# A change to a kernel

A Trainium2 kernel in raw Bass. Each change is traced through the code before it is run; then its result is given, and at the end why.

## The inputs

The reference program's inputs, by name, type and shape:

~~~text
x: float32 [1, 1024, 128]
ctx_768: float32 [1, 6404, 96]
L0_xattn_Wq: float32 [128, 128]
L0_xattn_bq: float32 [128]
L0_xattn_Wk: float32 [96, 128]
L0_xattn_bk: float32 [128]
L0_xattn_Wv: float32 [96, 128]
L0_xattn_bv: float32 [128]
L0_ffn_Wg: float32 [8, 128]
L0_ffn_ln_scale: float32 [8, 128]
L0_ffn_ln_bias: float32 [8, 128]
L0_ffn_W1: float32 [8, 128, 32]
L0_ffn_b1: float32 [8, 32]
L0_ffn_W2: float32 [8, 32, 128]
L0_ffn_b2: float32 [8, 128]
L1_xattn_Wq: float32 [128, 512]
L1_xattn_Wk: float32 [96, 512]
L1_xattn_Wv: float32 [96, 512]
L1_xattn_Wo: float32 [512, 128]
L1_xattn_bo: float32 [128]
L1_ffn_gw: float32 [128, 32]
L1_ffn_gb: float32 [32]
L1_ffn_w1: float32 [32, 128, 64]
L1_ffn_b1: float32 [32, 64]
L1_ffn_w3: float32 [32, 128, 64]
L1_ffn_b3: float32 [32, 64]
L1_ffn_w2: float32 [32, 64, 128]
L1_ffn_b2: float32 [32, 128]
L1_ffn_sw1: float32 [128, 128]
L1_ffn_sb1: float32 [128]
L1_ffn_sw3: float32 [128, 128]
L1_ffn_sb3: float32 [128]
L1_ffn_sw2: float32 [128, 128]
L1_ffn_sb2: float32 [128]
~~~

## The kernel

This version passes the check below. Parts that the changes do not touch are left out, as marked.

~~~python
from contextlib import ExitStack
import concourse.bass as bass
from concourse import mybir
F32 = mybir.dt.float32
F32R = mybir.dt.float32r
BF16 = mybir.dt.bfloat16
U32 = mybir.dt.uint32
ALU = mybir.AluOpType
ACT = mybir.ActivationFunctionType
AX = mybir.AxisListType.X
P = 128
TOK = 1024
TT = TOK // P
HALF = TOK // 2
D = 128
KEYS = 6404
CD = 96
KT = 126
TILES = 51
CH = 3
CHUNKS = TILES // CH
CK = CH * KT
PADDED = TILES * KT
PAD_AT = KEYS - (TILES - 1) * KT
HEADS = 8
HD = 64
# ... lines 27 to 29 left out
E1, H1 = 32, 64
G1 = E1 * H1 // P
GROUPS, TOPK = 8, 4
EPS = 1e-5
PAD_SCORE = -1e30
PAIR_W = 3 * P + 2
BANKS_S = 5
B_KEYS = 2
PAIRS = ((3, 4), (5, 6))
B_MAX = 3
B_AUX, B_ACC = 5, 7
FIRST_PAIRS, FIRST_KP = ((0, 1), (2, 3), (6, 7)), 4
EARLY = (3, 6, 9)
B_LOGITS, B_HIDDEN, B_SPREAD, B_MASK = 0, (1, 2, 3, 6), (5, 1, 2, 3), (7, 0)
GT = 4
GROUPS_H = -(-TILES // GT)
RING = 16
AHEAD = RING - 1
STEPS = TT // 2
PROBS = 2 * GT
LAST_ROWS = KEYS - (TILES - 1) * KT
def group_tiles(c):
    return min(GT, TILES - c * GT)
def rows_of(t):
    return LAST_ROWS if t == TILES - 1 else KT
def block_tiles(b):
    return range(b * GT, b * GT + group_tiles(b))
def projected_in(h, b):
    group = GROUPS_H * h + b + AHEAD
    return group if group < GROUPS_H * HEADS else None
def group_parts(g):
    n = group_tiles(g % GROUPS_H)
    return (0, slice(0, 2)), (1, slice(2, n))
def score_bank(t, half):
    return (2 * (t % GT) + half) % BANKS_S
def adds_to(h, t):
    return TILES * h + max(t, 1)
def key_bank(g):
    return FIRST_KP + g % 2 if g < EARLY[0] else FIRST_KP
def steps_in(h, b):
    group = GROUPS_H * h + b + AHEAD - 1
    if group >= GROUPS_H * HEADS:
        return [], [], []
    steps = [group * STEPS + i for i in range(STEPS)]
    middle = [GROUPS_H * STEPS + b] if h == 0 and b < STEPS else []
    return steps[:2], middle, steps[2:]
def by_vector(h, t):
    return h == HEADS - 1 or t % GT == GT - 1
def vector_done(h, t):
    before = h * (TILES // GT)
    return before + (max(t, 1) if h == HEADS - 1 else (t + 1) // GT)
def vector_adds(h, t):
    before = h * (TILES // GT)
    return before + (max(t, 1) if h == HEADS - 1 else t // GT + 1)
def build_program(nc, x, ctx_rows, ctx_t, a_wq, a_bq, a_wkt, a_bk, a_wv, a_bv,
# ... lines 85 to 88 left out
    with ExitStack() as ctx:
        def sb(name, shape, dt=F32):
            return ctx.enter_context(nc.sbuf_tensor(name, shape, dt))
        def sem(name):
            return ctx.enter_context(nc.semaphore(name))
        def sems(name, n):
            return [sem(f"{name}{i}") for i in range(n)]
        v_dram = nc.dram_tensor("v_scratch", [TILES, KT, HEADS * HD], F32, kind="Internal").ap()
        ps = ctx.enter_context(nc.psum_tensor("ps", [P, 8, HALF], F32))
        ident = sb("ident", [P, P])
        neg_ident = sb("neg_ident", [P, P])
        ones = sb("ones", [P, P])
        iota = sb("iota", [P, E1])
# ... lines 102 to 128 left out
        in_x, in_a, in_wv, in_f0, in_c, in_f1 = (sem(f"in_{n}") for n in ("x", "a", "wv", "f0", "c", "f1"))
# ... lines 130 to 146 left out
        PE_BIAS, PE_LOGITS, PE_HIDDEN, PE_MASK, PE_SPREAD, PE_OUT = 1, 2, (3, 4, 6, 7), 5, 8, 12
# ... lines 148 to 159 left out
        g_step, g_logits, g_exp, g_cw, g_cwt, g_cwtsb, g_spread_ready, g_store = (
            sem(f"g_{n}") for n in ("step", "logits", "exp", "cw", "cwt", "cwtsb", "spread_ready", "store"))
        g_xs, g_whi, g_wlo = sem("g_xs"), sem("g_whi"), sem("g_wlo")
        g_w13 = sems("g_w13", 2)
        g_w, g_u, g_silu, g_h, g_gate, g_hg, g_y, g_fin = (
            sems(f"g_{n}", 2) for n in ("w", "u", "silu", "h", "gate", "hg", "y", "fin"))
        top8 = sb("top8", [P, TT, 8])
        idx8 = sb("idx8", [P, TT, 8], U32)
        idxf8 = sb("idxf8", [P, TT, 8])
        mask_t = v_mem[0:E0, 5 * TOK:6 * TOK]
        hid0 = v_mem[:, 3 * TOK:5 * TOK].rearrange("p (g t) -> p g t", g=G0)
        used = [0]
        def over_ctx(*shape):
            n, at = 1, used[0]
            for m in shape:
                n *= m
            used[0] += n
            flat = ctx_mem[:, at:at + n]
            return flat.rearrange("p (a b) -> p a b", a=shape[0]) if len(shape) == 2 else flat
        gl, gp, cw = over_ctx(TT, E1), over_ctx(TT, E1), over_ctx(TT, E1)
        gm, gs = over_ctx(TT), over_ctx(TT)
        pmax, pmin, qmax, qmin, keep = (over_ctx(TT, GROUPS) for _ in range(5))
        cw_t, cw_r = over_ctx(TOK)[0:E1, :], over_ctx(TOK)[0:E1, :]
        x3_t, ranks = over_ctx(TOK), over_ctx(TT * TOPK * E1)
        pair_w = sb("pair_w", [P, 2, PAIR_W])
        with ExitStack() as first:
            def sb_a(name, shape, dt=F32):
                return first.enter_context(nc.sbuf_tensor(name, shape, dt))
            keys_hl = sb_a("keys_hl", [P, TILES, 2, KT], F32R)
            kslot = sb_a("kslot", [P, CH, 2, KT], F32R)
# ... lines 190 to 221 left out
        with ExitStack() as second:
            def sb_b(name, shape, dt=F32):
                return second.enter_context(nc.sbuf_tensor(name, shape, dt))
# ... lines 225 to 230 left out
        psums_v = xn[0:KT, :, :].rearrange("p t d -> p (t d)").rearrange("p (a b) -> p a b", a=2)
        k_full = probs[HD:P, 0:2, 0:GT * KT].rearrange("p b (n k) -> p b n k", k=KT)
        with ExitStack() as third:
            def sb_c(name, shape, dt=F32):
                return third.enter_context(nc.sbuf_tensor(name, shape, dt))
            parts = sb_c("parts", [P, 2 * TOK + 8 * P], F32R)
            cw_b = sb_c("cw_b", [E1, TOK], BF16)
            cw_3 = sb_c("cw_3", [3 * E1, TOK], BF16)
            silu = sb_c("silu", [P, 2, HALF])
            hgate = sb_c("hgate", [P, 2, HALF])
            gw = sb_c("gw", [P, E1])
            gb = sb_c("gb", [P, E1])
            b2_1 = sb_c("b2_1", [E1, D])
            sb2 = sb_c("sb2", [P, 1])
            spread1 = sb_c("spread1", [3 * E1, G1, P], BF16)
        x_hi, x_lo = parts[:, 0:TOK], parts[:, TOK:2 * TOK]
        w_parts = parts[:, 2 * TOK:2 * TOK + 8 * P].rearrange("p (s a c) -> p s a c", s=2, a=2)
        block = ctx.enter_context(nc.Block())
        crow_v = ctx_rows.rearrange("(n p) c -> n p c", p=KT)
        v_dram_v = v_dram.rearrange("n p (h d) -> h p n d", h=HEADS)
        def f32(ap):
            return ap.bitcast(F32)
        def halves(ap):
            return ap.rearrange("p (a b) -> p a b", a=2)
        def cols(half):
            return slice(half * HALF, (half + 1) * HALF)
        def context_lo(eng, q):
            part = slice(q * CHUNKS, (q + 1) * CHUNKS)
            eng.wait_ge(a_chi, q + 1)
            eng.tensor_tensor(keys_hl[0:CD, part, 1, :], ctx_f.rearrange("p (n k) -> p n k", k=KT)[:, part, :],
                              f32(keys_hl[0:CD, part, 0, :]), ALU.subtract).then_inc(a_clo, 1)
        def flat(ap):
            return ap.rearrange("p a b -> p (a b)")
        def tile_cols(t):
            return slice(t * P, (t + 1) * P)
        @block.sync
        def _(sp):
            sp.dma_start(x_tok[:, :, :], x.rearrange("(t p) d -> p t d", p=P)).then_inc(in_x, 16)
            sp.dma_start(ident[:, :], ident_in).then_inc(in_id, 16)
            for dst, src in ((wq0[:, :], a_wq), (bq0[:, :], a_bq), (wkt0[:, 0:CD], a_wkt), (wkt0[:, CD:CD + 1], a_bk),
                             (wv0[0:CD, 0:D], a_wv), (wv0[CD:CD + 1, 0:D], a_bv)):
                sp.dma_start(dst, src).then_inc(in_a, 16)
            for q in range(CH):
                part = slice(q * CHUNKS * KT, (q + 1) * CHUNKS * KT)
                sp.dma_start(ctx_f[:, part], ctx_t[:, part]).then_inc(in_ctx[q], 16)
            sp.dma_start(wv1_f, c_wv_in).then_inc(in_wv, 16)
            for dst, src in ((w1_in, f0_w1), (sc0, f0_scale), (bi0, f0_bias), (wgt, f0_wgt), (b1_0, f0_b1),
# ... lines 278 to 297 left out
            with sp.Fori(0, CHUNKS - 1) as g:
                k1 = sp.snap(g + 1)
                for j in range(CH):
                    sp.wait_ge(a_lo[j], k1)
                    sp.dma_start(vslot[:, j, 0:CD],
                                 crow_v[bass.ds(g * CH + CH + j, 1)].rearrange("a p c -> p (a c)")).then_inc(a_cslot[j], 16)
            for j in range(CH):
                sp.wait_ge(a_vout[j], 16 * CHUNKS)
# ... lines 306 to 311 left out
                sp.wait_ge(c_kp, GROUPS_H * (h - 1))
                sp.dma_start(wk1[:, h % 2, :], c_wk_in[h]).then_inc(c_wk[h % 2], 16)
                sp.wait_ge(c_attended, TILES * (h - 1))
                sp.dma_start(v_tiles[:, h % 2], v_dram_v[h]).then_inc(c_vload[h % 2], 16)
            sp.wait_ge(c_scored, 2 * TILES * HEADS)
            for dst, src in ((gw[:, :], f1_gw), (gb[:, :], f1_gb), (b2_1[:, :], f1_b2),
                             (sb2[:, :], f1_sb2), (spread1[:, :, :], spread1_in)):
                sp.dma_start(dst, src).then_inc(in_f1, 16)
            def load_up(m, split, s):
                sp.wait_ge(g_wlo, split)
                sp.dma_start(pair_w[:, s, 0:2 * P],
                             f1_pairs[bass.ds(m, 1), :, 0:2 * P].rearrange("a p c -> p (a c)")).then_inc(g_w13[s], 16)
            def load_down(m, used, s):
                for half in range(2):
                    sp.wait_ge(g_y[half], used)
                sp.dma_start(pair_w[:, s, 2 * P:PAIR_W],
                             f1_pairs[bass.ds(m, 1), :, 2 * P:PAIR_W].rearrange("a p c -> p (a c)")).then_inc(g_w[s], 16)
            for s in range(2):
                load_up(2 + s, 1 + s, s)
# ... lines 331 to 338 left out
            for half in range(2):
                sp.wait_ge(g_fin[half], 1)
                sp.dma_start(out_t[:, cols(half)], x3_t[:, cols(half)]).then_inc(g_store, 16)
            sp.wait_ge(g_store, 32)
        @block.gpsimd
        def _(pool):
# ... lines 345 to 368 left out
            with pool.Fori(0, CHUNKS) as g:
                vkeys = pool.snap(g + (CHUNKS + 1))
                k1 = pool.snap(g + 1)
                for j in range(CH):
                    pool.wait_ge(a_vkeys[j], vkeys)
                    pool.wait_ge(a_lo[(j - 1) % CH], k1 if j else g)
                    pool.tensor_tensor(rows_lo[:, j, :], vslot[:, j, 0:CD + 1], f32(rows_hi[:, j, :]),
                                       ALU.subtract).then_inc(a_lo[j], 1)
            pool.wait_ge(attended[CH - 1], CHUNKS)
            pool.memset(f32(q_low[0:HD, :, :]), 0.0).then_inc(q_zero, 1)
            for g in range(AHEAD):
# ... lines 380 to 382 left out
                if g == EARLY[-1]:
                    pool.wait_ge(ln_out, 3 * TT)
                    pool.wait_ge(in_c, 48)
                    pool.tensor_tensor(x_tok[:, :, :], x_tok[:, :, :], bo1[:, :].unsqueeze(1).to_broadcast([P, TT, D]),
                                       ALU.add).then_inc(c_bo, 1)
                    pool.wait_ge(c_bo, 1)
                if g == AHEAD - 1:
# ... lines 390 to 398 left out
                pool.tensor_tensor(ring[HD:P, g, 0:n, 1, :], k_full[:, g % 2, 0:n, :], f32(ring[HD:P, g, 0:n, 0, :]),
                                   ALU.subtract).then_inc(c_klo_first, 1)
            for h in range(HEADS):
                sums = psums[:, h % 2, :]
# ... lines 403 to 421 left out
            def w_lo(m1, s):
                pool.wait_ge(g_whi, m1)
                pool.tensor_tensor(w_parts[:, s, 1, :], pair_w[:, s, 0:2 * P], f32(w_parts[:, s, 0, :]),
                                   ALU.subtract).then_inc(g_wlo, 1)
# ... lines 426 to 432 left out
        def _(act):
            def std_of(n, twice=False):
                act.wait_ge(ln_var, n + 1)
                if twice:
                    act.activation(std[:, :], mean_var[:, :, 1], ACT.Sqrt, bias=eps2_col[:, :],
                                   scale=1.0 + EPS).then_inc(ln_std, 1)
                else:
                    act.activation(std[:, :], mean_var[:, :, 1], ACT.Sqrt, bias=eps_col[:, :]).then_inc(ln_std, 1)
            def turned(n, dst):
                act.wait_ge(tr_psum, 2 * n + 1)
                act.copy(dst[:, 0:HALF], ps[:, 6, :]).then_inc(tr_act, 1)
# ... lines 444 to 457 left out
            def v_keys(n, j):
                act.copy(kslot[0:CD, j, :, :].rearrange("p a k -> p (a k)"),
                         f32(keys_hl[0:CD, bass.ds(n, 1), :, :]).rearrange("p n a k -> p (n a k)")
                         ).then_inc(a_vkeys[j], 1)
            def v_evac(j, k1, sixteen_k):
                act.wait_ge(a_vproj[j], k1)
                act.wait_ge(a_vout[j], sixteen_k)
                act.copy(v_stage[:, j, :], ps[0:KT, 4 + j, :]).then_inc(a_vevac[j], 1)
# ... lines 466 to 478 left out
            def exp0(jj, kv, kp):
                act.wait_ge(a_padd[jj], kp)
                act.wait_ge(a_plo0[jj], kp)
                for half in range(2):
                    u = 2 * jj + half
                    act.wait_ge(scored[u], kv)
                    act.activation(probs0[:, jj, cols(half)], ps[0:KT, u, :], ACT.Exp, scale=float(D) ** -0.5)
            def exp0_hi(jj, kv, kp):
                for half in range(2):
                    u = 2 * jj + half
                    act.wait_ge((a_av0, attended)[half][(jj - 1) % CH], kv if jj else kp)
                    act.activation(p_hi[:, cols(half)], ps[0:KT, u, :], ACT.Exp,
                                   scale=float(D) ** -0.5).then_inc(exped[u], 1)
            def exp_tiles(k, k1, k2):
                exp0(1, k1, k)
                exp0_hi(0, k1, k)
                exp0(2, k1, k)
                exp0_hi(1, k1, k)
                if k2 is not None:
                    exp0(0, k2, k1)
                exp0_hi(2, k1, k)
# ... lines 500 to 505 left out
            def k_first(g):
                n = group_tiles(g % GROUPS_H)
                act.wait_ge(c_kp, g + 1)
                act.copy(ring[:, g, 0:n, 0, :],
                         ps[:, key_bank(g), 0:n * KT].rearrange("p (n k) -> p n k", k=KT)).then_inc(c_khi, 1)
                if g >= 2:
                    act.wait_ge(c_klo_first, g - 1)
                act.copy(k_full[:, g % 2, 0:n, :],
                         ps[HD:P, key_bank(g), 0:n * KT].rearrange("p (n k) -> p n k", k=KT)).then_inc(c_kfull, 1)
# ... lines 515 to 538 left out
            def q_hi(h, half, bank):
                act.wait_ge(c_qproj, 2 * h + half + 1)
                act.copy(q_heads[:, h % 3, cols(half)], ps[:, bank, :]).then_inc(c_qhi, 1)
            def q_rows(h):
                act.wait_ge(c_qhi, 2 * h + 2)
                if h >= 3:
                    act.wait_ge(c_scored, 2 * TILES * (h - 2))
                act.copy(q_low[HD:P, h % 3, :], f32(q_heads[0:HD, h % 3, :])).then_inc(c_qlow, 1)
            def k_hi_parts(g, bank):
                act.wait_ge(c_kp, g + 1)
                for part, tiles in group_parts(g):
                    for half in range(2):
                        ins = act.copy(ring[half * HD:(half + 1) * HD, g % RING, tiles, 0, :],
                                       ps[part * HD:(part + 1) * HD, bank, 0:(tiles.stop - tiles.start) * KT]
                                       .rearrange("p (n k) -> p n k", k=KT))
                ins.then_inc(c_khi, 1)
            def acc_out(h):
                act.wait_ge(c_attended, TILES * (h + 1))
                if h:
                    act.wait_ge(c_out, 2 * h)
                act.copy(acc_raw[:, :], ps[:, B_ACC, :]).then_inc(c_acc, 1)
            for half in range(2):
                q_hi(0, half, FIRST_PAIRS[2][half])
# ... lines 562 to 598 left out
            def w_hi(s, loads, last_up):
                act.wait_ge(g_w13[s], loads)
                if last_up is not None:
                    act.wait_ge(g_u[1], last_up)
                act.copy(w_parts[:, s, 0, :], pair_w[:, s, 0:2 * P]).then_inc(g_whi, 1)
            act.wait_ge(tr_act, 4)
            act.wait_ge(tr_dve, 4)
            act.copy(x_hi, xn_t[:, :]).then_inc(g_xs, 1)
            for s in range(2):
                w_hi(s, 16, None)
            act.wait_ge(g_exp, 1)
            act.activation(gp, gp, ACT.Exp).then_inc(g_exp, 1)
            turned(4, x3_t)
            def act_item(m, s, half, m1, loads):
                if half == 0:
                    act.wait_ge(g_w[s], loads)
                act.wait_ge(g_u[half], m1)
                if not (isinstance(m, int) and m == 0):
                    act.wait_ge(g_h[half], m)
                act.activation(silu[:, half, :], ps[:, half, :], ACT.Silu,
                               bias=pair_w[:, s, 3 * P:3 * P + 1]).then_inc(g_silu[half], 1)
            for half in range(2):
                act_item(0, 0, half, 1, 16)
            w_hi(0, 32, 1)
            act.wait_ge(g_cwt, 1)
            act.copy(halves(cw_t), ps[0:E1, 4:6, :]).then_inc(g_cwtsb, 1)
            def act_pairs(i, last):
                m = [act.snap(2 * i + n) for n in (1, 2, 3)]
                loads = [act.snap(16 * i + n) for n in (16, 32, 48)]
                for n in range(2):
                    for half in range(2):
                        act_item(m[n], 1 - n, half, m[n + 1], loads[n])
                    if not last:
                        w_hi(1 - n, loads[n + 1], m[n + 1])
# ... lines 633 to 636 left out
        def _(dve):
            def layernorm(n, src, dst):
# ... lines 639 to 648 left out
                for t in range(TT):
                    dve.tensor_scalar(dst[:, t, :], src[:, t, :], mean_var[:, t, 0:1], rstd[:, t:t + 1],
                                      ALU.subtract, ALU.mult).then_inc(ln_out, 1)
            def turned(n, dst):
                dve.wait_ge(tr_psum, 2 * n + 2)
                dve.tensor_copy(dst[:, HALF:TOK], ps[:, 7, :]).then_inc(tr_dve, 1)
# ... lines 655 to 660 left out
            dve.wait_ge(a_q, 2)
            dve.tensor_scalar(halves(q0_t), ps[:, 3:5, :], bq0[:, :], None, ALU.add).then_inc(a_qsb, 1)
            context_lo(dve, 1)
            dve.wait_ge(a_qhi, 1)
            dve.tensor_tensor(halves(q_all[0:CD, :]), ps[0:CD, 6:8, :], halves(f32(q_max[0:CD, :])),
                              ALU.subtract).then_inc(a_qlo, 1)
            dve.wait_ge(a_wvs, 1)
            dve.tensor_tensor(wv1_lo[0:CD, :], wv1_f, f32(wv1_hi[0:CD, :]), ALU.subtract).then_inc(a_wvs, 1)
            dve.wait_ge(in_id, 16)
            dve.tensor_scalar(neg_ident[:, :], ident[:, :], -1.0, None, ALU.mult).then_inc(neg_ready, 1)
            for g in range(CHUNKS):
                for i in range(TT):
# ... lines 673 to 675 left out
            dve.wait_ge(max_reduced, TT * CHUNKS)
            dve.tensor_reduce(row_max[:, :], chunk_max0[:, :, :], AX, ALU.max).then_inc(max_found, 1)
            def fill0(n, j):
                dve.tensor_copy(kslot[0:CD + 1, j, :, :].rearrange("p a k -> p (a k)"),
                                f32(keys_hl[0:CD + 1, bass.ds(n, 1), :, :]).rearrange("p n a k -> p (n a k)")
                                ).then_inc(slot_keys[j], 1)
# ... lines 682 to 690 left out
            dve.tensor_tensor(halves(q_shift[CD:CD + 1, :]), ps[CD:CD + 1, 3:5, :], halves(f32(q_max[CD:CD + 1, :])),
                              ALU.add).then_inc(shifted, 1)
            def context_rows_hi(j, k, k16):
                dve.wait_ge(a_cslot[j], k16)
                dve.wait_ge(attended[j], k)
                dve.tensor_copy(rows_hi[:, j, :], vslot[:, j, 0:CD + 1]).then_inc(a_vkeys[j], 1)
            def probs_lo(j, k1):
                for half in range(2):
                    dve.wait_ge(exped[2 * j + half], k1)
                    dve.tensor_tensor(p_lo[:, cols(half)], probs0[:, j, cols(half)], f32(p_hi[:, cols(half)]),
                                      ALU.subtract).then_inc((a_plo0, a_padd)[half][j], 1)
            with dve.Fori(0, CHUNKS - 1) as g:
                k1 = dve.snap(g + 1)
# ... lines 704 to 768 left out
            def q_lo(h, half, bank):
                dve.wait_ge(c_qhi, 2 * h + half + 1)
                q = q_heads[HD:P, h % 3, cols(half)]
                dve.tensor_tensor(q, ps[HD:P, bank, :], f32(q), ALU.subtract).then_inc(c_qlo, 1)
            def k_lo(g, bank):
                dve.wait_ge(c_khi, g + 1)
                for part, tiles in group_parts(g):
                    rows = slice(part * HD, (part + 1) * HD)
                    ins = dve.tensor_tensor(ring[HD:P, g % RING, tiles, 1, :],
                                            ps[rows, bank, 0:(tiles.stop - tiles.start) * KT]
                                            .rearrange("p (n k) -> p n k", k=KT),
                                            f32(ring[rows, g % RING, tiles, 0, :]), ALU.subtract)
                ins.then_inc(c_klo, 1)
            def maxima(step, count, banks):
                g, i = step // STEPS, 2 * (step % STEPS)
                h, c = divmod(g, GROUPS_H)
                dve.wait_ge(c_max, 2 * count + 2)
                dve.tensor_reduce(chunk_max[:, h % 2, i:i + 2, c], ps[:, banks[0]:banks[1] + 1, 0:group_tiles(c) * KT], AX,
                                  ALU.max).then_inc(c_reduced, 1)
            def row_maxima(h, count):
                dve.wait_ge(c_reduced, count)
                dve.tensor_reduce(row_max[:, :], chunk_max[:, h % 2, :, :], AX, ALU.max).then_inc(c_found, 1)
            def shift(h):
                dve.wait_ge(c_row, h + 1)
                for half in range(2):
                    tiles = TT // 2
                    dve.tensor_tensor(q_low[0:TT, h % 3, cols(half)].rearrange("p (t c) -> p t c", c=P),
                                      ps[0:TT, B_AUX, 0:P].unsqueeze(1).to_broadcast([TT, tiles, P]),
                                      diag[:, half * tiles:(half + 1) * tiles].unsqueeze(2).to_broadcast([TT, tiles, P]),
                                      ALU.mult).then_inc(c_shift, 1)
            def reciprocals(h):
                dve.wait_ge(c_sums, h + 1)
                if h:
                    dve.wait_ge(c_x, 2 * h)
                dve.reciprocal(rden[:, :], ps[:, B_AUX, 0:TT]).then_inc(c_rden, 1)
            def add_output(h, part, banks):
                dve.wait_ge(c_out, 2 * h + part + 1)
                dve.wait_ge(c_rden, h + 1)
                if h == 0 and part == 0:
                    dve.wait_ge(c_bo, 1)
                for u in (2 * part, 2 * part + 1):
                    for half in range(2):
                        t = half * (TT // 2) + u
                        ins = dve.scalar_tensor_tensor(out=x_tok[:, t, :], in0=ps[:, banks[half], tile_cols(u % 2)],
                                                       scalar=rden[:, t:t + 1], in1=x_tok[:, t, :],
                                                       op0=ALU.mult, op1=ALU.add)
                ins.then_inc(c_x, 1)
# ... lines 816 to 823 left out
            def add_rows(h, t):
# ... lines 825 to 828 left out
                if t > first:
                    dve.wait_ge(c_sumd, vector_adds(h, t) - 1)
                    dve.tensor_tensor(sums[0:r, :], sums[0:r, :], new[0:r, :], ALU.add).then_inc(c_sumd, 1)
                    return
                if h >= 2:
# ... lines 834 to 836 left out
                else:
                    dve.tensor_tensor(sums, probs[0:KT, (n - 1) % PROBS, HALF:TOK], new, ALU.add).then_inc(c_sumd, 1)
            count = GROUPS_H * STEPS
            for h in range(HEADS):
# ... lines 841 to 879 left out
            steps = [0]
            def link(ins):
                steps[0] += 1
                ins.then_inc(g_step, 1)
                dve.wait_ge(g_step, steps[0])
            dve.wait_ge(g_logits, 1)
            logits = ps[:, 0, 0:TT * E1].rearrange("p (t e) -> p t e", e=E1)
            def over(col, *shape):
                return col.unsqueeze(len(shape)).to_broadcast([P, *shape])
            dve.wait_ge(in_f1, 16 * 5)
            link(dve.tensor_tensor(gl, logits, gb[:, :].unsqueeze(1).to_broadcast([P, TT, E1]), ALU.add))
            link(dve.tensor_reduce(gm, gl, AX, ALU.max))
            dve.tensor_tensor(gp, gl, over(gm, TT, E1), ALU.subtract).then_inc(g_exp, 1)
            turned(4, x3_t)
            dve.wait_ge(g_exp, 2)
            link(dve.tensor_reduce(gs, gp, AX, ALU.add))
# ... lines 896 to 901 left out
            link(dve.tensor_tensor(qmin, members[:, :, :, 2], members[:, :, :, 3], ALU.min))
            link(dve.tensor_tensor(pmin, pmin, qmin, ALU.max))
            link(dve.tensor_tensor(qmin, pmax, qmax, ALU.min))
            link(dve.tensor_tensor(pmax, pmax, qmax, ALU.max))
            link(dve.tensor_tensor(pmin, pmin, qmin, ALU.max))
            link(dve.tensor_tensor(pmax, pmax, pmin, ALU.add))
            def first_four(values, width, chosen):
                for t in range(TT):
                    ins = dve.max(top8[:, t, :], values[:, t, :])
                link(ins)
                for t in range(TT):
                    ins = dve.max_index(idx8[:, t, :], top8[:, t, :], values[:, t, :])
                link(ins)
                link(dve.tensor_copy(idxf8[:, :, :], idx8[:, :, :]))
                hits = ranks[:, 0:TT * TOPK * width].rearrange("p (t r e) -> p t r e", t=TT, r=TOPK)
                link(dve.tensor_tensor(hits, iota[:, 0:width].unsqueeze(1).unsqueeze(1).to_broadcast([P, TT, TOPK, width]),
                                       idxf8[:, :, 0:TOPK].unsqueeze(3).to_broadcast([P, TT, TOPK, width]), ALU.is_equal))
                link(dve.tensor_reduce(chosen, hits.rearrange("p t r e -> p t e r"), AX, ALU.add))
            def gated(m, s, half, m1, shared=False):
                dve.wait_ge(g_silu[half], m1)
                if not shared:
                    dve.wait_ge(g_y[half], m)
                ins = dve.scalar_tensor_tensor(out=hgate[:, half, :], in0=ps[:, 2 + half, :],
                                               scalar=pair_w[:, s, 3 * P + 1:3 * P + 2], in1=silu[:, half, :],
                                               op0=ALU.add, op1=ALU.mult)
                ins.then_inc(g_h[half], 1)
                if not shared:
                    dve.wait_ge(g_h[half], m1)
                    dve.wait_ge(g_gate[half], m)
                    dve.tensor_tensor(hgate[:, half, :], ps[:, 4 + half, :], hgate[:, half, :],
                                      ALU.mult).then_inc(g_hg[half], 1)
            first_four(pmax, GROUPS, keep)
            for half in range(2):
                gated(0, 0, half, 1, shared=True)
            link(dve.tensor_scalar(keep, keep, 2.0, -2.0, ALU.mult, ALU.add))
            link(dve.tensor_tensor(gp.rearrange("p t (g m) -> p t g m", m=E1 // GROUPS), members,
                                   over(keep, TT, GROUPS, E1 // GROUPS), ALU.add))
            first_four(gp, E1, cw)
            dve.tensor_tensor(cw, cw, gl, ALU.mult).then_inc(g_cw, 1)
            dve.wait_ge(g_cwtsb, 1)
            link(dve.tensor_copy(cw_3[0:E1, :], cw_t))
            link(dve.tensor_tensor(cw_r, cw_t, cw_3[0:E1, :], ALU.subtract))
            link(dve.tensor_copy(cw_b[:, :], cw_r))
            link(dve.tensor_copy(cw_3[E1:2 * E1, :], cw_b[:, :]))
            link(dve.tensor_tensor(cw_r, cw_r, cw_b[:, :], ALU.subtract))
            dve.tensor_copy(cw_3[2 * E1:3 * E1, :], cw_r).then_inc(g_spread_ready, 1)
            with dve.Fori(0, G1 // 2) as i:
                m = [dve.snap(2 * i + n) for n in (1, 2, 3)]
                for n in range(2):
                    for half in range(2):
                        gated(m[n], 1 - n, half, m[n + 1])
            for half in range(2):
                dve.wait_ge(g_y[half], G1 + 1)
                dve.scalar_tensor_tensor(out=x3_t[:, cols(half)], in0=ps[:, 6 + half, :], scalar=sb2[:, :],
                                         in1=x3_t[:, cols(half)], op0=ALU.add, op1=ALU.add).then_inc(g_fin[half], 1)
        @block.tensor
        def _(pe):
            def turn(n, src, layernorm=None):
                for t in range(TT):
                    if layernorm is not None:
                        pe.wait_ge(ln_out, layernorm * TT + t + 1)
                    ins = pe.transpose(ps[:, 6 + t // 4, tile_cols(t % 4)], src[:, t, :], ident[:, :])
                    if t % 4 == 3:
                        ins.then_inc(tr_psum, 1)
            def turned(n):
                pe.wait_ge(tr_act, n + 1)
                pe.wait_ge(tr_dve, n + 1)
# ... lines 969 to 980 left out
            for g in range(CHUNKS):
                for i in range(TT):
# ... lines 983 to 986 left out
                    if i in (2, 4, 6):
# ... lines 988 to 997 left out
                        pe.matmul(v, kslot[0:CD, j, 0, :], wv1_lo[0:CD, :], start=False, stop=False)
                        pe.matmul(v, kslot[0:CD, j, 1, :], wv1_hi[0:CD, :], start=False, stop=True).then_inc(a_vproj[j], 1)
            pe.wait_ge(max_found, 1)
            pe.wait_ge(neg_ready, 1)
# ... lines 1002 to 1006 left out
            def scores0(jj, kv, kp):
                pe.wait_ge(slot_keys[jj], kv)
                for half in range(2):
                    u = 2 * jj + half
                    pe.wait_ge(exped[u], kp)
                    s = ps[0:KT, u, :]
                    pe.matmul(s, kslot[0:CD + 1, jj, 0, :], q_shift[0:CD + 1, cols(half)], start=True, stop=False)
                    pe.matmul(s, kslot[0:CD, jj, 0, :], q_all[0:CD, cols(half)], start=False, stop=False)
                    pe.matmul(s, kslot[0:CD + 1, jj, 1, :], q_pad[0:CD + 1, cols(half)], start=False,
                              stop=True).then_inc(scored[u], 1)
            def attend0(j, k1):
                pe.wait_ge(a_lo[j], k1)
                for half in range(2):
                    o = ps[0:CD + 1, 6 + half, :]
                    pe.wait_ge((a_plo0, a_padd)[half][j], k1)
                    pe.matmul(o, rows_hi[:, j, :], p_hi[:, cols(half)], start=False, stop=False, skip_group_check=True)
                    pe.matmul(o, rows_lo[:, j, :], p_hi[:, cols(half)], start=False, stop=False, skip_group_check=True)
                    pe.matmul(o, rows_hi[:, j, :], p_lo[:, cols(half)], start=False, stop=False,
                              skip_group_check=True).then_inc((a_av0, attended)[half][j], 1)
# ... lines 1026 to 1029 left out
            def chunk0(k, k1, k2):
                scores0(2, k1, k)
                attend0(0, k1)
                if k2 is not None:
                    scores0(0, k2, k1)
                attend0(1, k1)
                if k2 is not None:
                    scores0(1, k2, k1)
                attend0(2, k1)
# ... lines 1039 to 1075 left out
            def hidden(n):
                g, half = n // 2, n % 2
                pe.matmul(ps[:, B_HIDDEN[n], :], w1s[:, tile_cols(g)], xn_t[:, cols(half)], start=True, stop=True).then_inc(f_pe, 1)
# ... lines 1079 to 1094 left out
            def out(t):
                return ps[:, B_MASK[t // 4], tile_cols(t % 4)]
# ... lines 1097 to 1110 left out
            def q_proj(h, half, bank):
                if half == 0:
                    pe.wait_ge(c_wq[h % 2], 16 * (h // 2 + 1))
                pe.matmul(ps[:, bank, :], wq1[:, h % 2, :], xn_t[:, cols(half)], start=True, stop=True).then_inc(c_qproj, 1)
            def k_proj_parts(g, bank):
                h, c = divmod(g, GROUPS_H)
                if c == 0:
                    pe.wait_ge(c_wk[h % 2], 16 * (h // 2 + 1))
                for part, tiles in group_parts(g):
                    at, width = (c * GT + tiles.start) * KT, (tiles.stop - tiles.start) * KT
                    ins = pe.matmul(ps[part * HD:(part + 1) * HD, bank, 0:width], wk1[:, h % 2, 0:HD],
                                    ctx_f[:, at:at + width], start=True, stop=True)
                ins.then_inc(c_kp, 1)
            def max_scores(step, banks):
                g, i = step // STEPS, 2 * (step % STEPS)
                h, c = divmod(g, GROUPS_H)
                pe.wait_ge(c_khi, g + 1)
                pe.wait_ge(c_qhi, 2 * h + 2)
                pe.wait_ge(c_qlow, h + 1)
                for half, q in enumerate((q_heads, q_low)):
                    rows = slice(half * HD, (half + 1) * HD)
                    pe.matmul(ps[:, banks[half], 0:group_tiles(c) * KT], q[rows, h % 3, tile_cols(i + half)],
                              ring[rows, g % RING, 0:group_tiles(c), 0, :], start=True, stop=True).then_inc(c_max, 1)
            def row_shift(h):
                pe.wait_ge(c_found, h + 1)
                pe.matmul(ps[0:TT, B_AUX, 0:P], row_max[:, :], neg_ident[:, :], start=True, stop=True).then_inc(c_row, 1)
# ... lines 1137 to 1177 left out
            def sum_rows(h):
                pe.wait_ge(c_sum, adds_to(h, TILES - 1 if h == HEADS - 1 else TILES))
                pe.wait_ge(c_sumd, vector_done(h, TILES - 1))
                for t in range(TT):
                    rows = psums[:, h % 2, tile_cols(t)]
                    if h == HEADS - 1 and t >= TT // 2:
                        rows = psums_v[:, h % 2, tile_cols(t - TT // 2)]
                    ins = pe.matmul(ps[:, B_AUX, t:t + 1], rows, ones[0:KT, 0:1], start=True, stop=True)
                ins.then_inc(c_sums, 1)
            def project_out(h, part, banks):
                if part == 0:
                    pe.wait_ge(c_acc, h + 1)
                    pe.wait_ge(c_rden, h + 1)
                for u in (2 * part, 2 * part + 1):
                    for half in range(2):
                        rows = slice(half * HD, (half + 1) * HD)
                        ins = pe.matmul(ps[:, banks[half], tile_cols(u % 2)], acc_raw[rows, tile_cols(u)], wo1[rows, h, :],
                                        start=True, stop=True)
                ins.then_inc(c_out, 1)
# ... lines 1197 to 1270 left out
            pe.wait_ge(c_x, 2 * HEADS - 2)
            sum_rows(HEADS - 1)
            for part in range(2):
                project_out(HEADS - 1, part, PAIRS[part])
            turn(3, xn, 3)
            turned(3)
            pe.wait_ge(in_f1, 16 * 5)
            for t in range(TT):
                o = ps[:, 0, t * E1:(t + 1) * E1]
                ins = pe.matmul(o, xn_t[:, tile_cols(t)], gw[:, :], start=True, stop=True)
            ins.then_inc(g_logits, 1)
            turn(4, x_tok)
            def up(m, s, half, m1, shared=False):
                pe.wait_ge(g_wlo, m1)
                if not shared:
                    pe.wait_ge(g_h[half], m)
                for w in range(2):
                    o = ps[:, 2 * w + half, :]
                    hi, lo = w_parts[:, s, 0, tile_cols(w)], w_parts[:, s, 1, tile_cols(w)]
                    pe.matmul(o, hi, x_hi[:, cols(half)], start=True, stop=False)
                    pe.matmul(o, hi, x_lo[:, cols(half)], start=False, stop=False)
                    ins = pe.matmul(o, lo, x_hi[:, cols(half)], start=False, stop=True)
                ins.then_inc(g_u[half], 1)
            def gate(pair, half):
                pe.wait_ge(g_hg[half], pair)
                pe.matmul(ps[:, 4 + half, :], spread1[:, bass.ds(pair, 1), :].rearrange("p a c -> p (a c)"),
                          cw_3[:, cols(half)], start=True, stop=True).then_inc(g_gate[half], 1)
            def down(s, half, ready, count, start=False, stop=False):
                pe.wait_ge(ready[half], count)
                pe.matmul(ps[:, 6 + half, :], pair_w[:, s, 2 * P:3 * P], hgate[:, half, :], start=start, stop=stop,
                          skip_group_check=True).then_inc(g_y[half], 1)
            pe.wait_ge(g_step, 1)
            pe.wait_ge(g_xs, 2)
            for half in range(2):
                up(0, 0, half, 1, shared=True)
            turned(4)
            for half in range(2):
                down(0, half, g_h, 1, start=True)
            up(1, 1, 0, 2)
            pe.wait_ge(g_cw, 1)
            for t in range(TT):
                ins = pe.transpose(ps[0:E1, 4 + t // 4, tile_cols(t % 4)], cw[:, t, :], ident[:, :])
            ins.then_inc(g_cwt, 1)
            pe.wait_ge(g_cwtsb, 1)
            for half in range(2):
                pe.matmul(ps[:, 6 + half, :], b2_1[:, :], cw_t[:, cols(half)], start=False, stop=False, skip_group_check=True)
            pe.wait_ge(g_spread_ready, 1)
            gate(0, 0)
            def two_pairs(i, last):
                m1, m2 = pe.snap(2 * i + 1), pe.snap(2 * i + 2)
                m3 = pe.snap(2 * i + 3)
                up(m1, 1, 1, m2)
                gate(m1 - 1, 1)
                down(1, 0, g_hg, m1)
                up(m2, 0, 0, m3)
                gate(m1, 0)
                down(1, 1, g_hg, m1)
                up(m2, 0, 1, m3)
                gate(m1, 1)
                down(0, 0, g_hg, m2, stop=last)
                if not last:
                    up(m3, 1, 0, pe.snap(2 * i + 4))
                    gate(m2, 0)
                down(0, 1, g_hg, m2, stop=last)
            with pe.Fori(0, G1 // 2 - 1) as i:
                two_pairs(i, False)
            two_pairs(G1 // 2 - 1, True)
def kernel(**inputs):
    import numpy as np
    import concourse.bacc as bacc
    import ml_dtypes
    from concourse.bass_utils import run_bass_kernel_spmd
    a = {n: np.asarray(v) for n, v in inputs.items()}
    c = np.ascontiguousarray
    context = a["ctx_768"][0]
    context = np.concatenate([context, context[KEYS - (PADDED - KEYS):]], 0)
    w1, w3, w2 = a["L1_ffn_w1"], a["L1_ffn_w3"], a["L1_ffn_w2"]
# ... lines 1348 to 1353 left out
    wq = a["L1_xattn_Wq"].reshape(D, HEADS, HD).transpose(1, 0, 2)
    wk = a["L1_xattn_Wk"].reshape(CD, HEADS, HD).transpose(1, 0, 2)
    wo = a["L1_xattn_Wo"].reshape(HEADS, HD, D).transpose(1, 0, 2)
    spread0 = np.zeros((E0, G0, P), np.float32)
    for e in range(E0):
        spread0[e, e // EG0, (e % EG0) * H0:(e % EG0 + 1) * H0] = 1.0
    spread1 = np.zeros((3 * E1, G1, P), ml_dtypes.bfloat16)
    for e in range(E1):
        for part in range(3):
            spread1[part * E1 + e, e // 2, (e % 2) * H1:(e % 2 + 1) * H1] = 1.0
    arrays = {
        "x": a["x"][0],
        "ctx_rows": context,
        "ctx_t": context.T,
        "a_wq": a["L0_xattn_Wq"],
        "a_bq": a["L0_xattn_bq"].reshape(D, 1),
# ... lines 1370 to 1384 left out
        "c_bo": np.tile(a["L1_xattn_bo"], (P, 1)),
        "f1_gw": a["L1_ffn_gw"],
        "f1_gb": np.tile(a["L1_ffn_gb"], (P, 1)),
        "f1_pairs": np.stack(pairs[-1:] + pairs[:-1]),
        "f1_b2": a["L1_ffn_b2"],
        "f1_sb2": a["L1_ffn_sb2"].reshape(D, 1),
        "ident": np.eye(P, dtype=np.float32),
        "iota": np.tile(np.arange(E1, dtype=np.float32), (P, 1)),
        "spread0": spread0,
        "spread1": spread1,
    }
    arrays = {f"in_{n}": c(v) for n, v in arrays.items()}
    nc = bacc.Bacc("TRN2", target_bir_lowering=False, num_devices=1)
    args = [nc.dram_tensor(n, v.shape, mybir.dt.from_np(v.dtype), kind="ExternalInput").ap() for n, v in arrays.items()]
    out_t = nc.dram_tensor("out_t", [D, TOK], F32, kind="ExternalOutput").ap()
    build_program(nc, *args, out_t)
# ... lines 1401 to 1403 left out
~~~

## The check

Each version is built for the chip and then run in the instruction-level simulator with its race detector on. The run must end, and the outputs must be finite and agree with the reference within bounds. A version can fail by a data race, a semaphore race, a deadlock, NaN or inf, wrong values, a read of memory that it has not written, or a refusal by the build. The simulator fills memory that was never written with NaN and refuses most reads of bytes that still belong to an earlier tile.

## Change 1, to the kernel above

~~~diff
--- before.py
+++ after.py
@@ -3,7 +3,6 @@
 from concourse import mybir
 F32 = mybir.dt.float32
 F32R = mybir.dt.float32r
-BF16 = mybir.dt.bfloat16
 U32 = mybir.dt.uint32
 ALU = mybir.AluOpType
 ACT = mybir.ActivationFunctionType
@@ -33,6 +32,7 @@
 EPS = 1e-5
 PAD_SCORE = -1e30
 PAIR_W = 3 * P + 2
+MARK, UNUSED = 9.0, -9.0
 BANKS_S = 5
 B_KEYS = 2
 PAIRS = ((3, 4), (5, 6))
@@ -179,8 +179,8 @@
         gl, gp, cw = over_ctx(TT, E1), over_ctx(TT, E1), over_ctx(TT, E1)
         gm, gs = over_ctx(TT), over_ctx(TT)
         pmax, pmin, qmax, qmin, keep = (over_ctx(TT, GROUPS) for _ in range(5))
-        cw_t, cw_r = over_ctx(TOK)[0:E1, :], over_ctx(TOK)[0:E1, :]
-        x3_t, ranks = over_ctx(TOK), over_ctx(TT * TOPK * E1)
+        cw_t = over_ctx(TOK)[0:E1, :]
+        x3_t = over_ctx(TOK)
         pair_w = sb("pair_w", [P, 2, PAIR_W])
         with ExitStack() as first:
             def sb_a(name, shape, dt=F32):
@@ -234,15 +234,15 @@
             def sb_c(name, shape, dt=F32):
                 return third.enter_context(nc.sbuf_tensor(name, shape, dt))
             parts = sb_c("parts", [P, 2 * TOK + 8 * P], F32R)
-            cw_b = sb_c("cw_b", [E1, TOK], BF16)
-            cw_3 = sb_c("cw_3", [3 * E1, TOK], BF16)
+            cw_parts = sb_c("cw_parts", [2 * E1, TOK], F32R)
+            spread1 = sb_c("spread1", [2 * E1, G1, P], F32R)
             silu = sb_c("silu", [P, 2, HALF])
             hgate = sb_c("hgate", [P, 2, HALF])
+            spread_raw = sb_c("spread_raw", [2 * E1, G1 * P])
             gw = sb_c("gw", [P, E1])
             gb = sb_c("gb", [P, E1])
             b2_1 = sb_c("b2_1", [E1, D])
             sb2 = sb_c("sb2", [P, 1])
-            spread1 = sb_c("spread1", [3 * E1, G1, P], BF16)
         x_hi, x_lo = parts[:, 0:TOK], parts[:, TOK:2 * TOK]
         w_parts = parts[:, 2 * TOK:2 * TOK + 8 * P].rearrange("p (s a c) -> p s a c", s=2, a=2)
         block = ctx.enter_context(nc.Block())
@@ -315,7 +315,7 @@
                 sp.dma_start(v_tiles[:, h % 2], v_dram_v[h]).then_inc(c_vload[h % 2], 16)
             sp.wait_ge(c_scored, 2 * TILES * HEADS)
             for dst, src in ((gw[:, :], f1_gw), (gb[:, :], f1_gb), (b2_1[:, :], f1_b2),
-                             (sb2[:, :], f1_sb2), (spread1[:, :, :], spread1_in)):
+                             (sb2[:, :], f1_sb2), (spread_raw[0:E1, :], spread1_in), (spread_raw[E1:2 * E1, :], spread1_in)):
                 sp.dma_start(dst, src).then_inc(in_f1, 16)
             def load_up(m, split, s):
                 sp.wait_ge(g_wlo, split)
@@ -606,6 +606,8 @@
             act.copy(x_hi, xn_t[:, :]).then_inc(g_xs, 1)
             for s in range(2):
                 w_hi(s, 16, None)
+            act.wait_ge(in_f1, 16 * 6)
+            act.copy(spread1[:, :, :].rearrange("p a c -> p (a c)"), spread_raw[:, :])
             act.wait_ge(g_exp, 1)
             act.activation(gp, gp, ACT.Exp).then_inc(g_exp, 1)
             turned(4, x3_t)
@@ -621,7 +623,9 @@
                 act_item(0, 0, half, 1, 16)
             w_hi(0, 32, 1)
             act.wait_ge(g_cwt, 1)
-            act.copy(halves(cw_t), ps[0:E1, 4:6, :]).then_inc(g_cwtsb, 1)
+            act.copy(halves(cw_parts[0:E1, :]), ps[0:E1, 1:4:2, :]).then_inc(g_cwtsb, 1)
+            act.wait_ge(g_spread_ready, 1)
+            act.copy(halves(cw_t), ps[0:E1, 1:4:2, :]).then_inc(g_cwtsb, 1)
             def act_pairs(i, last):
                 m = [act.snap(2 * i + n) for n in (1, 2, 3)]
                 loads = [act.snap(16 * i + n) for n in (16, 32, 48)]
@@ -886,7 +890,7 @@
             logits = ps[:, 0, 0:TT * E1].rearrange("p (t e) -> p t e", e=E1)
             def over(col, *shape):
                 return col.unsqueeze(len(shape)).to_broadcast([P, *shape])
-            dve.wait_ge(in_f1, 16 * 5)
+            dve.wait_ge(in_f1, 16 * 6)
             link(dve.tensor_tensor(gl, logits, gb[:, :].unsqueeze(1).to_broadcast([P, TT, E1]), ALU.add))
             link(dve.tensor_reduce(gm, gl, AX, ALU.max))
             dve.tensor_tensor(gp, gl, over(gm, TT, E1), ALU.subtract).then_inc(g_exp, 1)
@@ -905,18 +909,14 @@
             link(dve.tensor_tensor(pmax, pmax, qmax, ALU.max))
             link(dve.tensor_tensor(pmin, pmin, qmin, ALU.max))
             link(dve.tensor_tensor(pmax, pmax, pmin, ALU.add))
-            def first_four(values, width, chosen):
+            def first_four(values, width, marked):
                 for t in range(TT):
                     ins = dve.max(top8[:, t, :], values[:, t, :])
                 link(ins)
+                link(dve.memset(top8[:, :, TOPK:8], UNUSED))
                 for t in range(TT):
-                    ins = dve.max_index(idx8[:, t, :], top8[:, t, :], values[:, t, :])
+                    ins = dve.match_replace(marked[:, t, :], top8[:, t, :], values[:, t, :], MARK)
                 link(ins)
-                link(dve.tensor_copy(idxf8[:, :, :], idx8[:, :, :]))
-                hits = ranks[:, 0:TT * TOPK * width].rearrange("p (t r e) -> p t r e", t=TT, r=TOPK)
-                link(dve.tensor_tensor(hits, iota[:, 0:width].unsqueeze(1).unsqueeze(1).to_broadcast([P, TT, TOPK, width]),
-                                       idxf8[:, :, 0:TOPK].unsqueeze(3).to_broadcast([P, TT, TOPK, width]), ALU.is_equal))
-                link(dve.tensor_reduce(chosen, hits.rearrange("p t r e -> p t e r"), AX, ALU.add))
             def gated(m, s, half, m1, shared=False):
                 dve.wait_ge(g_silu[half], m1)
                 if not shared:
@@ -933,18 +933,14 @@
             first_four(pmax, GROUPS, keep)
             for half in range(2):
                 gated(0, 0, half, 1, shared=True)
-            link(dve.tensor_scalar(keep, keep, 2.0, -2.0, ALU.mult, ALU.add))
+            link(dve.tensor_scalar(keep, keep, MARK, 2.0, ALU.not_equal, ALU.mult))
             link(dve.tensor_tensor(gp.rearrange("p t (g m) -> p t g m", m=E1 // GROUPS), members,
-                                   over(keep, TT, GROUPS, E1 // GROUPS), ALU.add))
+                                   over(keep, TT, GROUPS, E1 // GROUPS), ALU.subtract))
             first_four(gp, E1, cw)
-            dve.tensor_tensor(cw, cw, gl, ALU.mult).then_inc(g_cw, 1)
+            dve.scalar_tensor_tensor(out=cw, in0=cw, scalar=MARK, in1=gl, op0=ALU.is_equal, op1=ALU.mult).then_inc(g_cw, 1)
             dve.wait_ge(g_cwtsb, 1)
-            link(dve.tensor_copy(cw_3[0:E1, :], cw_t))
-            link(dve.tensor_tensor(cw_r, cw_t, cw_3[0:E1, :], ALU.subtract))
-            link(dve.tensor_copy(cw_b[:, :], cw_r))
-            link(dve.tensor_copy(cw_3[E1:2 * E1, :], cw_b[:, :]))
-            link(dve.tensor_tensor(cw_r, cw_r, cw_b[:, :], ALU.subtract))
-            dve.tensor_copy(cw_3[2 * E1:3 * E1, :], cw_r).then_inc(g_spread_ready, 1)
+            dve.tensor_tensor(halves(cw_parts[E1:2 * E1, :]), ps[0:E1, 1:4:2, :], halves(f32(cw_parts[0:E1, :])),
+                              ALU.subtract).then_inc(g_spread_ready, 1)
             with dve.Fori(0, G1 // 2) as i:
                 m = [dve.snap(2 * i + n) for n in (1, 2, 3)]
                 for n in range(2):
@@ -1274,7 +1270,7 @@
                 project_out(HEADS - 1, part, PAIRS[part])
             turn(3, xn, 3)
             turned(3)
-            pe.wait_ge(in_f1, 16 * 5)
+            pe.wait_ge(in_f1, 16 * 6)
             for t in range(TT):
                 o = ps[:, 0, t * E1:(t + 1) * E1]
                 ins = pe.matmul(o, xn_t[:, tile_cols(t)], gw[:, :], start=True, stop=True)
@@ -1292,9 +1288,10 @@
                     ins = pe.matmul(o, lo, x_hi[:, cols(half)], start=False, stop=True)
                 ins.then_inc(g_u[half], 1)
             def gate(pair, half):
-                pe.wait_ge(g_hg[half], pair)
-                pe.matmul(ps[:, 4 + half, :], spread1[:, bass.ds(pair, 1), :].rearrange("p a c -> p (a c)"),
-                          cw_3[:, cols(half)], start=True, stop=True).then_inc(g_gate[half], 1)
+                if pair:
+                    pe.wait_ge(g_hg[half], pair)
+                pe.matmul(ps[:, 4 + half, :], spread1[:, pair, :],
+                          cw_parts[:, cols(half)], start=True, stop=True).then_inc(g_gate[half], 1)
             def down(s, half, ready, count, start=False, stop=False):
                 pe.wait_ge(ready[half], count)
                 pe.matmul(ps[:, 6 + half, :], pair_w[:, s, 2 * P:3 * P], hgate[:, half, :], start=start, stop=stop,
@@ -1309,16 +1306,15 @@
             up(1, 1, 0, 2)
             pe.wait_ge(g_cw, 1)
             for t in range(TT):
-                ins = pe.transpose(ps[0:E1, 4 + t // 4, tile_cols(t % 4)], cw[:, t, :], ident[:, :])
+                ins = pe.transpose(ps[0:E1, 1 + 2 * (t // 4), tile_cols(t % 4)], cw[:, t, :], ident[:, :])
             ins.then_inc(g_cwt, 1)
-            pe.wait_ge(g_cwtsb, 1)
+            pe.wait_ge(g_spread_ready, 1)
+            gate(0, 0)
+            pe.wait_ge(g_cwtsb, 2)
             for half in range(2):
                 pe.matmul(ps[:, 6 + half, :], b2_1[:, :], cw_t[:, cols(half)], start=False, stop=False, skip_group_check=True)
-            pe.wait_ge(g_spread_ready, 1)
-            gate(0, 0)
             def two_pairs(i, last):
-                m1, m2 = pe.snap(2 * i + 1), pe.snap(2 * i + 2)
-                m3 = pe.snap(2 * i + 3)
+                m1, m2, m3 = 2 * i + 1, 2 * i + 2, 2 * i + 3
                 up(m1, 1, 1, m2)
                 gate(m1 - 1, 1)
                 down(1, 0, g_hg, m1)
@@ -1329,16 +1325,14 @@
                 gate(m1, 1)
                 down(0, 0, g_hg, m2, stop=last)
                 if not last:
-                    up(m3, 1, 0, pe.snap(2 * i + 4))
+                    up(m3, 1, 0, 2 * i + 4)
                     gate(m2, 0)
                 down(0, 1, g_hg, m2, stop=last)
-            with pe.Fori(0, G1 // 2 - 1) as i:
-                two_pairs(i, False)
-            two_pairs(G1 // 2 - 1, True)
+            for i in range(G1 // 2):
+                two_pairs(i, i == G1 // 2 - 1)
 def kernel(**inputs):
     import numpy as np
     import concourse.bacc as bacc
-    import ml_dtypes
     from concourse.bass_utils import run_bass_kernel_spmd
     a = {n: np.asarray(v) for n, v in inputs.items()}
     c = np.ascontiguousarray
@@ -1357,10 +1351,9 @@
     spread0 = np.zeros((E0, G0, P), np.float32)
     for e in range(E0):
         spread0[e, e // EG0, (e % EG0) * H0:(e % EG0 + 1) * H0] = 1.0
-    spread1 = np.zeros((3 * E1, G1, P), ml_dtypes.bfloat16)
+    spread1 = np.zeros((E1, G1, P), np.float32)
     for e in range(E1):
-        for part in range(3):
-            spread1[part * E1 + e, e // 2, (e % 2) * H1:(e % 2 + 1) * H1] = 1.0
+        spread1[e, e // 2, (e % 2) * H1:(e % 2 + 1) * H1] = 1.0
     arrays = {
         "x": a["x"][0],
         "ctx_rows": context,
@@ -1391,7 +1384,7 @@
         "ident": np.eye(P, dtype=np.float32),
         "iota": np.tile(np.arange(E1, dtype=np.float32), (P, 1)),
         "spread0": spread0,
-        "spread1": spread1,
+        "spread1": spread1.reshape(E1, G1 * P),
     }
     arrays = {f"in_{n}": c(v) for n, v in arrays.items()}
     nc = bacc.Bacc("TRN2", target_bir_lowering=False, num_devices=1)
~~~

### Trace

1. The hunks, in order.
- Imports: `BF16` goes. Constants: `MARK, UNUSED = 9.0, -9.0` arrive.
- `over_ctx`: `cw_r` and `ranks` go, and `x3_t` moves down by TOK floats.
- Third stack: `cw_b` and `cw_3` become `cw_parts` [64, 1024] F32R. `spread1` becomes [64, 16, 128] F32R, and `spread_raw` [64, 2048] is new.
- sync: six loads instead of five on `in_f1`.
- ACT: waits `in_f1` 96, then copies `spread_raw` to `spread1`. Banks 1 and 3 are copied to `cw_parts[0:E1]`, and later to `cw_t`.
- DVE: `in_f1` 96. `first_four` uses memset and `match_replace`. The mask arithmetic changes, and one subtract replaces the three-way bf16 split.
- PE: `in_f1` 96. Transposes go to banks 1 and 3, `gate(0, 0)` comes before the b2 matmuls, and the pair loop is unrolled.
- Host: `spread1` becomes fp32 [32, 2048].

2. Space and offsets. The old third stack took 12288+2048+2048+4096+4096+128+128+512+4+4096 = 29444 bytes. The new one takes 12288+4096+8192+4096+4096+8192+772 = 41732. The first stack's `keys_hl` alone is 51·2·126·4 = 51408 bytes, so if the stacks overlay as their separate `ExitStack`s suggest, the peak does not grow.
In `over_ctx`, 768+16+320 = 1104 floats precede `cw_t`. `x3_t` now spans 2128 to 3152, disjoint from the rest and inside the 6426 columns that `ctx_f` needs.

3. Could the new stack lie over attention data still in use? The loads follow `sp.wait_ge(c_scored, 2 * TILES * HEADS)`, which ends the score matmuls but not the last attention. `spread_raw` now takes bytes 32768 to 40960 and `gw` starts at 40960. `ring` has indices up to 16·4·2·126 floats, 64512 bytes, and is a score operand. If it leads the second stack it covers all 41732 bytes. Its declaration is left out, so the printed lines show no overlap with a live tensor; this stays a residual risk.

4. Does anyone read the six loads too early? The increments total 96, and the printed consumers are PE (`gw`, `b2_1`), DVE (`gb`, `sb2`) and ACT (`spread_raw`), each waiting `16 * 6`. The Trainium skill's DMA page says only the full count shows that data landed; 96 is the full count of all six. Source [32, 2048] matches both destination halves.

5. `act.copy(spread1..., spread_raw[:, :])` carries no increment. What orders it before `gate`? The later ACT copy into `cw_parts` increments `g_cwtsb` to 1, DVE waits for that and increments `g_spread_ready`, and PE waits for `g_spread_ready` before `gate(0, 0)`. ACT is a strict FIFO per the Trainium skill's PSUM page, and `exp0` likewise leaves its activations to the increment in `exp0_hi`. The chain covers every later gate, since PE is past that wait.

6. Are banks 1 and 3 free for the transposes? `up` writes bank `2*w + half`: half 1 is banks 1 and 3, half 0 is banks 0 and 2. `up(0, 0, 1)` filled 1 and 3. ACT reads 1 for silu, then DVE reads 3 in `gated`, waiting `g_silu[1]` before incrementing `g_h[1]`. PE passes `down(0, half, g_h, 1)` for half 1, so both reads have ended. The following `up(1, 1, 0, 2)` touches only 0 and 2. Eight transposes then put t = 0..3 in bank 1 and 4..7 in bank 3, after `g_cw`.

7. Readers of those banks: ACT copies after `g_cwt`, DVE subtracts after `g_cwtsb` 1, ACT copies again after `g_spread_ready`. The two engines therefore never overlap in one bank. The next writer is `up(1, 1, 1, 2)`, after `pe.wait_ge(g_cwtsb, 2)`. No collision is reachable. `1:4:2` gives two banks, matching `halves` of a 1024-column row.

8. Could the new waits form a cycle? PE waits `g_spread_ready` 1; that needs DVE, which needs ACT's first copy, which needs `g_cwt`, already issued by PE. ACT's second copy needs only DVE. PE then gets `g_cwtsb` 2. ACT's `in_f1` wait depends only on sync's `c_scored`. `g_cwtsb` has a single incrementing engine, so neither wait can be met by a different increment.

9. Operand legality. The subtract has one PSUM input and one SBUF input, both at partition 0, with output at partition 32: one PSUM input, no pair of SBUF quadrants. `gate` has 64 rows on both operands, both F32R, each written as F32R by ACT or DVE, with a 512-column output in one bank. All 64 rows of `cw_parts` are written before use.

10. Values of the split: the hi row is the F32R-rounded value, the lo row the remainder, and `spread1` repeats its rows for both. Their sum recovers the weight up to the lo rounding, finer than the tolerance such splits serve elsewhere in this kernel.

11. Routing by hand. `pmax` adds two normalized exponentials, so it lies in about (0, 1]; `UNUSED` −9 cannot match, so entries 4 to 7 replace nothing. The top four become 9, and `keep` becomes 0 for a chosen group and 2 otherwise. `members - keep` equals the old `members + (2*chosen - 2)`.
On the second trip values lie in about (−2, 1], no −9 and no 9. `cw == MARK` gives 1 or 0, multiplied by `gl` as before. Could `match_replace` read an old `top8`? `link` waits after the maxima and again after the memset, and the last replacement is linked before `top8` is rewritten. Width 8 for groups fits an eight-value search.

12. Unrolled loop, G1 = 16. i = 0: m = 1, 2, 3; `gate(0, 1)`, `down(1, 0, g_hg, 1)`, `gate(1, 0)`. i = 3: m = 7, 8, 9, with `up(9, 1, 0, 10)`. i = 7: m = 15, 16, 17; `up(16, 0, 0, 17)` and `gate(15, 1)`, then both downs at 16 with `stop`. The largest gate index is 15, inside `spread1`. DVE expects `g_gate` 16: gates 0..15 per half give 16. `g_y` reaches 1+16 = 17 = `G1 + 1`. `if pair` drops only a wait for 0.

13. `gate(0, 0)` now precedes the b2 matmuls. It writes bank 4, whose projection readers finished before layernorm; b2 accumulates in banks 6 and 7 after the opening `down(..., start=True)`. The zero regions are different banks, so no bits are cleared there.

14. Weighing: no fault is found on the printed lines. The riskiest new access is the reuse of banks 1 and 3, closed by `pe.wait_ge(g_cwtsb, 2)`; the unseen second-stack layout is the remaining doubt. The forecast is that the version passes.

Verdict before the run: it passes the check (chance of passing: 79 in 100).

### Result

The version passed the check.

## Why change 1 passed

A near version failed with a data race:

~~~text
PsumBankConflict: PSUM bank conflict (core 0): DVE READ(ps) and the earlier Activation READ(ps) both use PSUM bank 4, partitions 0-31, and nothing orders them: the earlier instruction is Activation instruction #1572 and engine DVE is only synchronized with Activation instructions through #1571.
Prior Instruction I-4294 : ACT TensorCopy out=[dt.float32@ctx_mem_set+1104:[[6426, 32], [1, 1024]]] in=[dt.float32@ps_set+2048:[[4096, 32], [1, 1024]]]  update:S[g_cwtsb]++1
[cut]
~~~

From that version to this one:

~~~diff
--- before.py
+++ after.py
@@ -624,6 +624,7 @@
             w_hi(0, 32, 1)
             act.wait_ge(g_cwt, 1)
-            act.copy(halves(cw_parts[0:E1, :]), ps[0:E1, 4:6, :]).then_inc(g_cwtsb, 1)
-            act.copy(halves(cw_t), ps[0:E1, 4:6, :]).then_inc(g_cwtsb, 1)
+            act.copy(halves(cw_parts[0:E1, :]), ps[0:E1, 1:4:2, :]).then_inc(g_cwtsb, 1)
+            act.wait_ge(g_spread_ready, 1)
+            act.copy(halves(cw_t), ps[0:E1, 1:4:2, :]).then_inc(g_cwtsb, 1)
             def act_pairs(i, last):
                 m = [act.snap(2 * i + n) for n in (1, 2, 3)]
@@ -939,5 +940,5 @@
             dve.scalar_tensor_tensor(out=cw, in0=cw, scalar=MARK, in1=gl, op0=ALU.is_equal, op1=ALU.mult).then_inc(g_cw, 1)
             dve.wait_ge(g_cwtsb, 1)
-            dve.tensor_tensor(halves(cw_parts[E1:2 * E1, :]), ps[0:E1, 4:6, :], halves(f32(cw_parts[0:E1, :])),
+            dve.tensor_tensor(halves(cw_parts[E1:2 * E1, :]), ps[0:E1, 1:4:2, :], halves(f32(cw_parts[0:E1, :])),
                               ALU.subtract).then_inc(g_spread_ready, 1)
             with dve.Fori(0, G1 // 2) as i:
@@ -1306,11 +1307,11 @@
             pe.wait_ge(g_cw, 1)
             for t in range(TT):
-                ins = pe.transpose(ps[0:E1, 4 + t // 4, tile_cols(t % 4)], cw[:, t, :], ident[:, :])
+                ins = pe.transpose(ps[0:E1, 1 + 2 * (t // 4), tile_cols(t % 4)], cw[:, t, :], ident[:, :])
             ins.then_inc(g_cwt, 1)
+            pe.wait_ge(g_spread_ready, 1)
+            gate(0, 0)
             pe.wait_ge(g_cwtsb, 2)
             for half in range(2):
                 pe.matmul(ps[:, 6 + half, :], b2_1[:, :], cw_t[:, cols(half)], start=False, stop=False, skip_group_check=True)
-            pe.wait_ge(g_spread_ready, 1)
-            gate(0, 0)
             def two_pairs(i, last):
                 m1, m2, m3 = 2 * i + 1, 2 * i + 2, 2 * i + 3
~~~

The break point is bank sharing between ACT and DVE around the weight split. The Trainium skill's PSUM page gives the rule: two engines on one bank and quadrant at once collide, reads against reads included, and the chip does not arbitrate.

In the near version both ACT copies ran back to back from `ps[0:E1, 4:6, :]`. DVE waited only `dve.wait_ge(g_cwtsb, 1)`, which the first copy meets, so nothing ordered the second copy against the DVE read. The message fits: the prior copy writes `ctx_mem_set+1104`, which is `cw_t` (768+16+320 = 1104), and DVE is synchronized only through #1571, the instruction before it. The DVE side is cut; it is likely the `ALU.subtract` reading `ps[0:E1, 4:6, :]`.

Now `act.wait_ge(g_spread_ready, 1)` holds the second copy until that subtract has finished. The move to `1:4:2` would not by itself order the pair, which still shares both banks. It does let `gate(0, 0)` write bank 4 while ACT still reads banks 1 and 3; PE writes those again in `up(1, 1, 1, 2)`, after `pe.wait_ge(g_cwtsb, 2)`. On a chip the near version could collide (not run).

The trace in hindsight. The forecast was right. Step 7 decided it: "ACT copies again after `g_spread_ready`" is the order that the near version lacked, though step 14 named the reuse of banks 1 and 3, closed by `pe.wait_ge(g_cwtsb, 2)`, as the riskiest access instead. The recounted numbers hold: 29444 and 41732 bytes, 1104 floats, 96 on `in_f1`, 16 gates per half, 17 on `g_y`. Step 3 rested on the left-out declaration of `ring`, step 13 on left-out layernorm lines, and step 10 guessed that the split's rounding is fine enough. The pass settles these doubts for the simulator's check only.

To carry over. When a change makes two engines read the same PSUM result, with one of them reading it twice, check that a wait orders each read of one engine against the other's in that bank and quadrant, since a count met by the first read leaves the second free.
